# A change to a kernel

A Trainium2 kernel in raw Bass. Each change is traced through the code before it is run; then its result is given, and at the end why.

## The inputs

The reference program's inputs, by name, type and shape:

~~~text
L0_attn_x: float32 [4, 512, 256]
L0_attn_wq_codes: float32 [256, 2048]
L0_attn_wq_scales: float32 [8, 2048]
L0_attn_bq: float32 [2048]
L0_attn_wk_codes: float32 [256, 2048]
L0_attn_wk_scales: float32 [8, 2048]
L0_attn_bk: float32 [2048]
L0_attn_wv_codes: float32 [256, 2048]
L0_attn_wv_scales: float32 [8, 2048]
L0_attn_bv: float32 [2048]
L0_attn_wo_codes: float32 [2048, 256]
L0_attn_wo_scales: float32 [64, 256]
L0_attn_bo: float32 [256]
L0_ffn_W: float32 [256, 256]
L0_ffn_gate_w: float32 [8, 256]
L0_ffn_A: float32 [8, 16, 256]
L0_ffn_B: float32 [8, 256, 16]
L0_c: float32 [4, 256]
L0_wmod: float32 [256, 1536]
~~~

## The kernel

This version passes the check below. Parts that the changes do not touch are left out, as marked.

~~~python
import concourse.bass as bass
from concourse import mybir
from contextlib import ExitStack
def kernel_body(
    nc: bass.Bass,
    x: bass.AP,
    wq_codes: bass.AP,
    wq_scales: bass.AP,
    bq: bass.AP,
    wk_codes: bass.AP,
    wk_scales: bass.AP,
    bk: bass.AP,
# ... lines 13 to 25 left out
):
# ... lines 27 to 31 left out
    B, S, D = x.shape
    FEAT = wq_codes.shape[1]
    HD = 128
    P = 128
    PAIRS = FEAT // (2 * HD)
    PW = 2 * HD
    DC = D // P
    QT = S // P
# ... lines 40 to 42 left out
    SPP = SPB * B
    EXP, RANK = lora_a.shape[0], lora_a.shape[1]
    ER = EXP * RANK
    O = ffn_w.shape[0]
    LORA_ALPHA = 16.0
    EPS = 1e-5
    MODS = wmod.shape[1] // P
    SA, CA, GA, SB, CB, GB = (DC * i for i in range(6))
    NT = B * QT
    SCORE_SCALE = float(HD) ** -0.5
    assert D == 256 and S == 512 and ER == P and B == 4
    with ExitStack() as ctx:
        def sb(name, shape, dt=f32):
            return ctx.enter_context(nc.sbuf_tensor(name, shape, dt))
        def sem(name):
            return ctx.enter_context(nc.semaphore(name))
        ident = sb("ident", [P, P])
        x_nat = sb("x_nat", [P, NT, D])
        hT_hi = sb("hT_hi", [P, DC, B * S], f32r)
        hT_lo = sb("hT_lo", [P, DC, B * S], f32r)
# ... lines 63 to 75 stand in the diff
        v_lo = sb("v_lo", [P, 2, QT, PW], f32r)
        v32 = sb("v32", [P, 2, PW])
        prob = sb("prob", [P, QT, S])
        pT_hi = sb("pT_hi", [P, 2, QT, S], f32r)
        pT_lo = sb("pT_lo", [P, 2, QT, S], f32r)
        o_hi, o_lo = sb("o_hi", [P, S], f32r), sb("o_lo", [P, S], f32r)
        neg_max = sb("neg_max", [P, QT])
# ... lines 83 to 116 stand in the diff
        hot1 = sb("hot1", [P, QT, EXP])
# ... lines 118 to 125 stand in the diff
        score_ps = [bank("score0"), bank("score1")]
# ... lines 127 to 137 stand in the diff
        ln_step, ln_var, ln_rstd, z_ok = (sem(n) for n in ("ln_step", "ln_var", "ln_rstd", "z_ok"))
        h_tr, h_ev, h_hi, h_lo = (sem(n) for n in ("h_tr", "h_ev", "h_hi", "h_lo"))
        w_prod = {m: sem(f"w{m}_prod") for m in "qkvo"}
        wq_scaled = sem("wq_scaled")
        w_hi_ok = {m: sem(f"w{m}_hi_ok") for m in "qkvo"}
        w_ok = {m: sem(f"w{m}_ok") for m in "qkvo"}
        q_mm, q_hi_ok, q_ok = sem("q_mm"), sem("q_hi_ok"), sem("q_ok")
        k_mm, k_hi_ok, k_ok = sem("k_mm"), sem("k_hi_ok"), sem("k_ok")
        v_mm, v_hi_ok, v32_ok, v_ok = sem("v_mm"), sem("v_hi_ok"), sem("v32_ok"), sem("v_ok")
        s_mm, max_ok, exp_ok, inv_ok, prob_ok = (sem(n) for n in ("s_mm", "max_ok", "exp_ok", "inv_ok", "prob_ok"))
        p_tr, p_hi_ok, p_ok = sem("p_tr"), sem("p_hi_ok"), sem("p_ok")
        o_mm, o_hi_ok, o_ok = sem("o_mm"), sem("o_hi_ok"), sem("o_ok")
        y_mm, y_ok = sem("y_mm"), sem("y_ok")
        yg_ok, x1_tr, x1_ok, z2_tr, z2_ev = (sem(n) for n in ("yg_ok", "x1_tr", "x1_ok", "z2_tr", "z2_ev"))
        ag_mm, router_step, margin_ok, e2_ok, f_mm = (sem(n) for n in ("ag_mm", "router_step", "margin_ok", "e2_ok", "f_mm"))
        hw_ok, hw_tr, hwT_ok, res_t, res_ok = (sem(n) for n in ("hw_ok", "hw_tr", "hwT_ok", "res_t", "res_ok"))
        stored = [sem("stored0"), sem("stored1")]
# ... lines 155 to 160 stand in the diff
            return slice(b * S, (b + 1) * S)
        def ag_view(u):
            return (qv_ps, ky_ps)[u][:, 0:2 * (ER + EXP)].rearrange("p (t n) -> p t n", t=2)
# ... lines 164 to 177 stand in the diff
                    sp.dma_start(codes[m][:, :, :], rows[:, bass.ds(2 * p, 2), :]).then_inc(ld_w[m], 16)
# ... lines 179 to 185 left out
                for c in range(DC):
                    start = PW * p + c * NB * FEAT
                    src = bass.AP(SCALES[m].tensor, start, [[FEAT, NB], [0, BLK], [1, PW]])
# ... lines 189 to 202 stand in the diff
                    load_weights(m, p)
                sp.wait_ge(w_ok["o"], 2 * p)
                load_weights("o", p)
# ... lines 206 to 211 stand in the diff
                sp.dma_start(rows, res[:, i % 2]).then_inc(stored[i % 2], 16)
            for u in range(2):
                sp.wait_ge(stored[u], 16 * B)
        @block.gpsimd
        def _(pool):
            pool.memset(ident[:, :], 0.0).then_inc(ident_0, 1)
            pool.wait_ge(ident_0, 1)
            pool.affine_select(out=ident[:, :], in_=ident[:, :], compare_op=ALU.not_equal, fill=1.0,
                               base=0, pattern=[[-1, P]], channel_multiplier=1).then_inc(ident_ok, 1)
            pool.memset(minus_half[:, :], -0.5).then_inc(half_ok, 1)
            for e in range(EXP):
                pool.memset(iota8[:, :, e:e + 1], float(e)).then_inc(iota_ok, 1)
            pool.wait_ge(half_ok, 1)
            def inverse_std(i, par):
                pool.wait_ge(ln_var, i + 1)
                pool.tensor_tensor(rstd[:, par], var_eps[:, par], minus_half[:, :].to_broadcast([P, QT]),
                                   ALU.pow).then_inc(ln_rstd, 1)
# ... lines 229 to 235 left out
            def parts(m, p, j):
                if m == "v":
                    cut, done = (slice(None), slice(None), slice(None)), p
                elif m == "o":
                    cut, done = (slice(None), j, slice(None)), 2 * p + j
                else:
                    cut, done = (slice(None), slice(None), slice(j * HD, (j + 1) * HD)), 2 * p + j
                pool.wait_ge(w_prod[m], p + 1)
# ... lines 244 to 256 stand in the diff
                pool.tensor_tensor(v_lo[:, par, 2 * half:2 * half + 2, :], v32[:, :, :],
                                   v_hi[:, par, 2 * half:2 * half + 2, :].bitcast(f32), ALU.subtract).then_inc(v_ok, 1)
# ... lines 259 to 273 stand in the diff
                        if s < 6:
                            product("vqko"[s - 2], p + 1)
                        else:
                            pool.wait_ge(k_mm, n + 1)
                            parts("q", p + 1, s - 6)
                            parts("k", p + 1, s - 6)
                    if not (last and s >= SPP - SPB):
# ... lines 281 to 287 stand in the diff
            for b in range(B):
# ... lines 289 to 312 stand in the diff
                act.activation(q_hi[:, :], qv_ps[:, :], ACT.Identity, bias=bias_now[:, 0, j:j + 1]).then_inc(q_hi_ok, 1)
# ... lines 314 to 316 left out
            def v_high(count, par, half):
# ... lines 318 to 322 left out
                act.activation(v32[:, :, :], ps, ACT.Copy).then_inc(v32_ok, 1)
            def count_is_late(count):
                return not (isinstance(count, int) and count == 1)
# ... lines 326 to 335 stand in the diff
                    n = SPP * p + s
                    start, end = first and s == 0, last and s == SPP - 1
                    for i in range(QT):
                        act.wait_ge(max_ok, QT * n + i + 1)
                        if not start:
# ... lines 341 to 346 stand in the diff
                                       bias=bias_now[:, 2, (s - 1) % 2:(s - 1) % 2 + 1]).then_inc(o_hi_ok, 1)
                    def prob_high(i):
                        act.wait_ge(p_tr, QT * n + i + 1)
                        act.activation(pT_hi[:, s % 2, :, i * P:(i + 1) * P],
                                       tr_ps[i % 2][:, :].rearrange("p (k q) -> p k q", k=QT), ACT.Copy).then_inc(p_hi_ok, 1)
                    if s == 0 and not start:
                        act.wait_ge(o_hi_ok, n)
                    prob_high(0)
                    if s == 0:
                        act.activation(bias_now[:, 2], bias[:, 2, bass.ds(2 * p, 2)], ACT.Copy).then_inc(bias_ok, 1)
                        act.wait_ge(bias_ok, 2 * p + 2)
                    if not end:
                        q_high(n + 2, (s + 1) % 2)
                    prob_high(1)
# ... lines 361 to 366 stand in the diff
                            act.wait_ge(k_hi_ok, n + 2)
                        v_high(n + 3, (batch_of(s) + 1) % 2, s % 2)
                    if s == SPP - 2 and not last:
                        act.activation(bias_now[:, 0:2], bias[:, 0:2, bass.ds(2 * p + 2, 2)], ACT.Copy).then_inc(bias_ok, 1)
                        act.wait_ge(bias_ok, 2 * p + 3)
                    if s == 2 and not last:
                        scale_codes(p + 1)
            pair(0, first=True)
# ... lines 375 to 383 stand in the diff
                    if b >= 2:
                        act.wait_ge(f_mm, 2 * (b - 1))
                    act.activation(h2T[:, b % 2, c], tr_ps[c][:, :], ACT.Identity, bias=modT[:, SB + c, b:b + 1],
                                   scale=modT[:, CB + c, b:b + 1]).then_inc(z2_ev, 1)
                act.wait_ge(margin_ok, b + 1)
                act.activation(top[:, 4], top[:, 3], ACT.Exp).then_inc(e2_ok, 1)
                act.wait_ge(hw_tr, b + 1)
# ... lines 391 to 414 stand in the diff
                dve.wait_ge(ln_step, steps[0])
                for t in range(QT):
                    dve.bn_aggr(mv[:, par, t], stats[:, par, t]).then_inc(ln_step, 1)
# ... lines 418 to 434 stand in the diff
                link(dve.tensor_scalar(tmp[1], src, 0.0, 2.0, ALU.is_ge, ALU.mult))
# ... lines 436 to 459 stand in the diff
                                         op0=ALU.add, op1=ALU.subtract).then_inc(q_ok, 1)
# ... lines 461 to 468 left out
            def y_add(count, b, c, fresh):
                ps = (y_ps, ky_ps)[c]
                dve.wait_ge(y_mm, count)
                if fresh:
                    dve.tensor_copy(yT[:, c, tokens(b)], ps[:, :]).then_inc(y_ok, 1)
                else:
                    dve.tensor_tensor(yT[:, c, tokens(b)], ps[:, :], yT[:, c, tokens(b)], ALU.add).then_inc(y_ok, 1)
# ... lines 476 to 485 left out
            def pair(p, first=False, last=False):
# ... lines 487 to 492 stand in the diff
                                          negate=True).then_inc(max_ok, 1)
                    def inverse(i):
                        dve.wait_ge(exp_ok, QT * n + i + 1)
                        dve.reciprocal(inv_sum[:, i:i + 1], row_sum[:, i:i + 1]).then_inc(inv_ok, 1)
                    def prob_low(i):
                        dve.wait_ge(p_hi_ok, QT * n + i + 1)
                        dve.tensor_tensor(pT_lo[:, s % 2, :, i * P:(i + 1) * P],
# ... lines 500 to 505 stand in the diff
                    inverse(1)
# ... lines 507 to 512 stand in the diff
                    if not end:
                        q_low(n + 2, head_slice(p, s + 1))
                    prob_low(1)
                    if not end:
                        k_low(n + 2, head_slice(p, s + 1))
# ... lines 518 to 538 stand in the diff
                    t = b * QT + 2 * u
                    dve.tensor_tensor(x_nat[:, t:t + 2], score_ps[1][:, :].rearrange("p (t d) -> p t d", t=2),
                                      x_nat[:, t:t + 2], ALU.add).then_inc(x1_ok, 1)
# ... lines 542 to 547 stand in the diff
                chained[0] += 1
                ins.then_inc(router_step, 1)
# ... lines 550 to 583 left out
            def result(b):
                for u in range(2):
# ... lines 586 to 589 left out
                    dve.tensor_tensor(res[:, u], (o_ps, y_ps)[u][:, :].rearrange("p (t d) -> p t d", t=2),
# ... lines 591 to 597 stand in the diff
                router(b)
# ... lines 599 to 602 left out
        def _(pe):
            def three(dst, a, b_, first, last, group_check=True):
                (a_hi, a_lo), (b_hi, b_lo) = a, b_
                pe.matmul(dst, a_hi, b_hi, start=first, stop=False)
# ... lines 607 to 640 stand in the diff
                    ins = three(dst[:, :], (w_hi[m][cut], w_lo[m][cut]),
                                (hT_hi[:, c, tokens(b)], hT_lo[:, c, tokens(b)]), c == 0, c == DC - 1)
                return ins
            def project_v(b, half):
                for t in range(2):
                    first = b * S + (2 * half + t) * P
                    for c in range(DC):
                        cut = (slice(None), c, slice(first, first + P))
# ... lines 649 to 676 stand in the diff
                             kt == 0, kt == QT - 1)
# ... lines 678 to 680 left out
            def pair(p, first=False, last=False):
                for s in range(SPP):
# ... lines 683 to 690 left out
                    for i in range(QT):
# ... lines 692 to 696 left out
# ... lines 697 to 710 stand in the diff
                            ins = pe.transpose(tr_ps[i % 2][:, kt * P:(kt + 1) * P], prob[:, i, kt * P:(kt + 1) * P], ident[:, :])
                        ins.then_inc(p_tr, 1)
                    transpose_probs(0)
                    if not end:
                        if first:
                            pe.wait_ge(h_lo, DC * (batch_of(nxt) + 1 if nxt else B))
                        if s >= SPP - 1 or s == 0:
# ... lines 718 to 723 stand in the diff
                            pe.wait_ge(w_ok["k"], 2 * p + (3 if s else 2))
                        if not early:
                            pe.wait_ge(y_ok, DC * (n - 1))
# ... lines 727 to 736 left out
                    if not start:
# ... lines 738 to 740 left out
                        if not early:
                            pe.wait_ge(y_ok, DC * (n - 1) - 1)
                        out_project(0, prev % 2).then_inc(y_mm, 1)
# ... lines 744 to 751 stand in the diff
            pair(PAIRS - 1, last=True)
            N = SPP * PAIRS
            pe.wait_ge(p_ok, QT * N)
            pe.wait_ge(o_ok, N - 1)
# ... lines 756 to 765 stand in the diff
                        pe.wait_ge(x1_ok, 2 * b + u)
                    pe.wait_ge(yg_ok, DC * (b + 1))
                    for t in range(2):
                        for c in range(DC):
# ... lines 770 to 776 stand in the diff
# ... lines 777 to 830 left out
~~~

## The check

Each version is built for the chip and then run in the instruction-level simulator with its race detector on. The run must end, and the outputs must be finite and agree with the reference within bounds. A version can fail by a data race, a semaphore race, a deadlock, NaN or inf, wrong values, a read of memory that it has not written, or a refusal by the build. The simulator fills memory that was never written with NaN and refuses most reads of bytes that still belong to an earlier tile.

## Change 1, to the kernel above

~~~diff
--- before.py
+++ after.py
@@ -63,13 +63,13 @@
         hT32 = sb("hT32", [P, 2, S])
         z = sb("z", [P, 2, QT, D])
         yT = sb("yT", [P, DC, B * S])
-        wmod_sb = yT[:, :, :].rearrange("p c n -> p (c n)")[:, 0:DC * MODS * P].rearrange(
-            "p (c n) -> p c n", c=DC)
+        wmod_1 = yT[:, :, 0:(GA - SA) * P]
         w_hi = {m: sb(f"w{m}_hi", [P, 2, PW], f32r) for m in "qkvo"}
         w_lo = {m: sb(f"w{m}_lo", [P, 2, PW], f32r) for m in "qkvo"}
-        codes = {m: sb(f"w{m}_c", [P, 2, PW]) for m in "qkvo"}
-        scales = {m: sb(f"w{m}_s", [P, 2, PW]) for m in "qkvo"}
-        w32 = {m: sb(f"w{m}_32", [P, 2, PW]) for m in "qkvo"}
+        stage = sb("stage", [P, 12, 2 * PW])
+        def staged(i):
+            return {m: stage[:, i + 3 * "qkvo".index(m)].rearrange("p (c n) -> p c n", c=2) for m in "qkvo"}
+        codes, scales, w32 = staged(0), staged(1), staged(2)
         q_hi, q_lo = sb("q_hi", [P, S], f32r), sb("q_lo", [P, S], f32r)
         k_hi, k_lo = sb("k_hi", [P, S], f32r), sb("k_lo", [P, S], f32r)
         v_hi = sb("v_hi", [P, 2, QT, PW], f32r)
@@ -83,34 +83,38 @@
         row_sum = sb("row_sum", [P, QT])
         inv_sum = sb("inv_sum", [P, QT])
         NH = FEAT // P
-        VECS = 3 * NH + DC * B + DC
+        VECS = 3 * NH + DC
+        c_raw = sb("c_raw", [B * DC, P])
         vec_raw = sb("vec_raw", [VECS, P])
         vecT = sb("vecT", [P, VECS])
         bias = vecT[:, 0:3 * NH].rearrange("p (n h) -> p n h", n=3)
-        cT = vecT[:, 3 * NH:3 * NH + DC * B].rearrange("p (c b) -> p c b", c=DC)
-        bo_sb = vecT[:, 3 * NH + DC * B:VECS]
+        bo_sb = vecT[:, 3 * NH:VECS]
         bias_now = sb("bias_now", [P, 3, 2])
-        c_exp = sb("c_exp", [P, DC, B])
-        c_silu = sb("c_silu", [P, DC, B])
+        c_exp = sb("c_exp", [P, B * DC])
+        c_silu = sb("c_silu", [P, B * DC])
         modT = sb("modT", [P, MODS, B])
-        mod_t = sb("mod_t", [P, 2, DC, B])
         gb_row = sb("gb_row", [P, B, D])
         stats = sb("stats", [P, 2, QT, 6])
         mv = sb("mv", [P, 2, QT, 2])
         rstd = sb("rstd", [P, 2, QT])
         var_eps = sb("var_eps", [P, 2, QT])
         minus_half = sb("minus_half", [P, 1])
-        w_raw = prob[:, 0].rearrange("p (c d) -> p c d", c=O // P)
-        a_raw = prob[:, 1, 0:D]
-        g_raw = prob[0:EXP, 2, 0:D]
-        b_raw = prob[:, 3, 0:O].rearrange("p (c e r) -> p c e r", c=O // P, e=EXP)
+        MOD2 = (MODS - GA) * P
+        wmod_2 = stage[:, 0:4].rearrange("p i n -> p (i n)").rearrange("p (c n) -> p c n", c=DC)
+        w_raw = stage[:, 4].rearrange("p (c d) -> p c d", c=O // P)
+        a_raw = stage[:, 5, 0:D]
+        g_raw = stage[0:EXP, 5, D:2 * D]
+        b_raw = stage[:, 6, 0:O].rearrange("p (c e r) -> p c e r", c=O // P, e=EXP)
+        mod_row = stage[0:B, 7:9].rearrange("b i n -> b (i n)")
+        guard_t = stage[0:B, 9].rearrange("b (i n) -> b i n", i=2)
+        pick = stage[0:B, 10].rearrange("k (b n) -> k b n", b=B)
+        hw = stage[:, 4].rearrange("p (t n) -> p t n", n=ER)
+        hwT = stage[:, 5]
         wT = sb("wT", [P, DC, O])
         agT = sb("agT", [P, DC, ER + EXP])
         bT = sb("bT", [P, O])
         iota8 = sb("iota8", [P, QT, EXP])
         h2T = sb("h2T", [P, 2, DC, S])
-        c_wide = h2T[:, 0].rearrange("p c (b q) -> p c b q", b=B)
-        gb_t = h2T[:, :, :, :].rearrange("p i c s -> p (i c s)").rearrange("p (i b d) -> p i b d", i=2, b=B)
         logit = sb("logit", [P, QT, EXP])
         masked = sb("masked", [P, QT, EXP])
         cand = sb("cand", [P, QT, EXP])
@@ -118,8 +122,6 @@
         hot2 = sb("hot2", [P, QT, EXP])
         top = sb("top", [P, 8, QT])
         wmat = sb("wmat", [P, QT, EXP])
-        hw = w32["q"][:, :, :].rearrange("p c (t n) -> p (c t) n", n=ER)
-        hwT = w32["k"][:, :, :].rearrange("p c n -> p (c n)")
         res = hT32[:, :, :].rearrange("p i (t d) -> p i t d", t=2)
         def bank(name):
             return ctx.enter_context(nc.psum_tensor(name, [P, S], f32))
@@ -127,11 +129,13 @@
         tr_ps = [bank("tr0"), bank("tr1")]
         qv_ps, ky_ps, o_ps, y_ps = bank("qv"), bank("ky"), bank("o"), bank("y")
         ident_0, ident_ok, iota_ok, half_ok = (sem(n) for n in ("ident_0", "ident_ok", "iota_ok", "half_ok"))
-        ld_vec, vec_tr, vec_ok, ld_wmod, ld_ffn = (sem(n) for n in ("ld_vec", "vec_tr", "vec_ok", "ld_wmod", "ld_ffn"))
+        ld_c, c_tr, ld_vec, vec_tr, vec_ok, ld_wmod, ld_wmod2, ld_ffn = (
+            sem(n) for n in ("ld_c", "c_tr", "ld_vec", "vec_tr", "vec_ok", "ld_wmod", "ld_wmod2", "ld_ffn"))
         ld_x = [sem(f"ld_x{b}") for b in range(B)]
         ld_w = {m: sem(f"ld_w{m}") for m in "qkvo"}
-        c_exped, silu_step, mod_mm, mod_ev, mod_ok, gbb_mm, gbb_ok = (
-            sem(n) for n in ("c_exped", "silu_step", "mod_mm", "mod_ev", "mod_ok", "gbb_mm", "gbb_ok"))
+        c_exped, silu_step, mod_mm, mod_ok = (sem(n) for n in ("c_exped", "silu_step", "mod_mm", "mod_ok"))
+        mod2_mm, mod2_ev, pick_ok, ga_ok, gb_ok, mod2_tr, gbb_mm, gbb_ok = (
+            sem(n) for n in ("mod2_mm", "mod2_ev", "pick_ok", "ga_ok", "gb_ok", "mod2_tr", "gbb_mm", "gbb_ok"))
         silu_ok = sem("silu_ok")
         bias_ok = sem("bias_ok")
         ffn_tr, ffn_ev = sem("ffn_tr"), sem("ffn_ev")
@@ -155,6 +159,7 @@
         CODES = dict(q=wq_codes, k=wk_codes, v=wv_codes, o=wo_codes)
         SCALES = dict(q=wq_scales, k=wk_scales, v=wv_scales, o=wo_scales)
         LDW = 16 * 3
+        INPUT_AT = {1: 2, 3: 3}
         def batch_of(s):
             return (s % SPP) // SPB
         def tokens(b):
@@ -164,14 +169,10 @@
         block = ctx.enter_context(nc.Block())
         @block.sync
         def _(sp):
-            for i, vec in enumerate((bq, bk, bv)):
-                sp.dma_start(vec_raw[i * NH:(i + 1) * NH, :], vec.rearrange("(h p) -> h p", p=P)).then_inc(ld_vec, 16)
-            for c in range(DC):
-                at = 3 * NH + c * B
-                sp.dma_start(vec_raw[at:at + B, :], cond[:, c * P:(c + 1) * P]).then_inc(ld_vec, 16)
-            sp.dma_start(vec_raw[VECS - DC:VECS, :], bo.rearrange("(c p) -> c p", p=P)).then_inc(ld_vec, 16)
+            sp.dma_start(c_raw[:, :], cond.rearrange("b (c p) -> (b c) p", p=P)).then_inc(ld_c, 16)
             sp.dma_start(x_nat[:, 0:QT], x[0].rearrange("(t p) d -> p t d", p=P)).then_inc(ld_x[0], 16)
-            sp.dma_start(wmod_sb, wmod.rearrange("(c p) n -> p c n", p=P)).then_inc(ld_wmod, 16)
+            cols = wmod.rearrange("(c p) n -> p c n", p=P)
+            sp.dma_start(wmod_1, cols[:, :, 0:GA * P]).then_inc(ld_wmod, 16)
             def load_weights(m, p):
                 if m == "o":
                     rows = CODES[m].rearrange("(h p) d -> p h d", p=P)
@@ -189,14 +190,11 @@
                     sp.dma_start(scales[m][:, c], src).then_inc(ld_w[m], 16)
             for m in "qkv":
                 load_weights(m, 0)
+            for i, vec in enumerate((bq, bk, bv, bo)):
+                sp.dma_start(vec_raw[i * NH:min((i + 1) * NH, VECS), :], vec.rearrange("(h p) -> h p", p=P)).then_inc(ld_vec, 16)
             for b in range(1, B):
                 sp.dma_start(x_nat[:, b * QT:(b + 1) * QT], x[b].rearrange("(t p) d -> p t d", p=P)).then_inc(ld_x[b], 16)
             load_weights("o", 0)
-            sp.dma_start(w_raw[:, :, :], ffn_w.rearrange("(c p) d -> p c d", p=P)).then_inc(ld_ffn, 16)
-            sp.dma_start(a_raw[:, :], lora_a.rearrange("e r d -> (e r) d")).then_inc(ld_ffn, 16)
-            sp.dma_start(g_raw[:, :], gate_w).then_inc(ld_ffn, 16)
-            for c in range(O // P):
-                sp.dma_start(b_raw[:, c], lora_b[:, c * P:(c + 1) * P, :].rearrange("e p r -> p e r")).then_inc(ld_ffn, 16)
             def next_pair(p):
                 for m in "vqk":
                     sp.wait_ge(w_ok[m], (1 if m == "v" else 2) * p)
@@ -206,6 +204,14 @@
             next_pair(1)
             with sp.Fori(2, PAIRS) as p:
                 next_pair(p)
+            for m in "vqk":
+                sp.wait_ge(w_ok[m], (1 if m == "v" else 2) * PAIRS)
+            sp.dma_start(wmod_2, cols[:, :, GA * P:MODS * P]).then_inc(ld_wmod2, 16)
+            sp.dma_start(w_raw, ffn_w.rearrange("(c p) d -> p c d", p=P)).then_inc(ld_ffn, 16)
+            sp.dma_start(a_raw, lora_a.rearrange("e r d -> (e r) d")).then_inc(ld_ffn, 16)
+            sp.dma_start(g_raw, gate_w).then_inc(ld_ffn, 16)
+            for c in range(O // P):
+                sp.dma_start(b_raw[:, c], lora_b[:, c * P:(c + 1) * P, :].rearrange("e p r -> p e r")).then_inc(ld_ffn, 16)
             for i in range(2 * B):
                 sp.wait_ge(res_ok, i + 1)
                 rows = out[i // 2, (i % 2) * 2 * P:(i % 2 + 1) * 2 * P, :].rearrange("(t p) d -> p t d", p=P)
@@ -244,13 +250,17 @@
                 pool.tensor_tensor(w_hi[m][cut], codes[m][cut], scales[m][cut], ALU.mult).then_inc(w_hi_ok[m], 1)
                 pool.wait_ge(w_hi_ok[m], done + 1)
                 pool.tensor_tensor(w_lo[m][cut], w32[m][cut], w_hi[m][cut].bitcast(f32), ALU.subtract).then_inc(w_ok[m], 1)
+            def input_lo(b):
+                for c in range(DC):
+                    pool.wait_ge(h_hi, DC * b + c + 1)
+                    pool.tensor_tensor(hT_lo[:, c, tokens(b)], hT32[:, c], hT_hi[:, c, tokens(b)].bitcast(f32),
+                                       ALU.subtract).then_inc(h_lo, 1)
             inverse_std(0, 0)
-            for m in "qkv":
+            for m in "qv":
                 product(m, 0)
                 for j in range(1 if m == "v" else 2):
                     parts(m, 0, j)
-            for b in range(1, B):
-                inverse_std(b, b % 2)
+            inverse_std(1, 1)
             def v_low(count, par, half):
                 pool.wait_ge(v_hi_ok, count)
                 pool.wait_ge(v32_ok, count)
@@ -259,15 +269,19 @@
             v_low(1, 0, 0)
             v_low(2, 0, 1)
             product("o", 0)
-            def pair(p, last=False):
+            def pair(p, first=False, last=False):
                 for s in range(SPP):
                     n = SPP * p + s
                     for i in range(QT):
                         pool.wait_ge(inv_ok, QT * n + i + 1)
                         pool.tensor_tensor(prob[:, i], prob[:, i], inv_sum[:, i:i + 1].to_broadcast([P, S]),
                                            ALU.mult).then_inc(prob_ok, 1)
+                    if first and s in INPUT_AT:
+                        inverse_std(INPUT_AT[s], INPUT_AT[s] % 2)
+                    if first and s - 1 in INPUT_AT:
+                        input_lo(INPUT_AT[s - 1])
                     if s < 2:
-                        if not (isinstance(p, int) and p == 0):
+                        if not first:
                             pool.wait_ge(y_mm, DC * (n - 1))
                         parts("o", p, s)
                     elif not last:
@@ -281,7 +295,7 @@
                         v_low(n + 3, (batch_of(s) + 1) % 2, s % 2)
                     if s == 5 and not last:
                         parts("v", p + 1, 0)
-            pair(0)
+            pair(0, first=True)
             with pool.Fori(1, PAIRS - 1) as p:
                 pair(p)
             pair(PAIRS - 1, last=True)
@@ -289,24 +303,28 @@
                 inverse_std(B + b, b % 2)
         @block.scalar
         def _(act):
-            act.wait_ge(vec_ok, 1)
-            act.activation(c_exp[:, :, :], cT[:, :, :], ACT.Exp, scale=-1.0).then_inc(c_exped, 1)
-            act.wait_ge(mod_mm, 1)
-            act.activation(modT[:, :, :], y_ps[:, 0:MODS * B].rearrange("p (j b) -> p j b", b=B), ACT.Copy).then_inc(mod_ev, 1)
+            act.wait_ge(c_tr, 1)
+            act.activation(c_exp[:, :], o_ps[:, 0:B * DC], ACT.Exp, scale=-1.0).then_inc(c_exped, 1)
             def scale_codes(p):
                 act.wait_ge(ld_w["q"], LDW * (p + 1))
                 act.activation(codes["q"][:, :, :], codes["q"][:, :, :], ACT.Copy, scale=SCORE_SCALE).then_inc(wq_scaled, 1)
             scale_codes(0)
+            act.wait_ge(mod_mm, 1)
+            act.activation(modT[:, SA:SA + DC], ky_ps[:, 0:DC * B].rearrange("p (j b) -> p j b", b=B), ACT.Copy).then_inc(mod_ok, 1)
+            act.activation(modT[:, CA:CA + DC], ky_ps[:, DC * B:2 * DC * B].rearrange("p (j b) -> p j b", b=B), ACT.Copy,
+                           bias=1.0).then_inc(mod_ok, 1)
+            act.wait_ge(mod_ok, 2)
+            def input_high(b, c, banks):
+                act.wait_ge(h_tr, DC * b + c + 1)
+                if b:
+                    act.wait_ge(h_lo, DC * (b - 1) + c + 1)
+                for dst, done in ((hT32[:, c], h_ev), (hT_hi[:, c, tokens(b)], h_hi)):
+                    act.activation(dst, banks[c][:, :], ACT.Identity, bias=modT[:, SA + c, b:b + 1],
+                                   scale=modT[:, CA + c, b:b + 1]).then_inc(done, 1)
+            for c in range(DC):
+                input_high(0, c, tr_ps)
             act.wait_ge(vec_ok, 2)
             act.activation(bias_now[:, 0:2], bias[:, 0:2, 0:2], ACT.Copy).then_inc(bias_ok, 1)
-            act.wait_ge(mod_ok, 1)
-            for i in range(B * DC):
-                b, c = i // DC, i % DC
-                act.wait_ge(h_tr, i + 1)
-                if i >= 2:
-                    act.wait_ge(h_lo, i - 1)
-                act.activation(hT32[:, i % 2], tr_ps[i % 2][:, :], ACT.Identity, bias=modT[:, SA + c, b:b + 1],
-                               scale=modT[:, CA + c, b:b + 1]).then_inc(h_ev, 1)
             act.wait_ge(bias_ok, 1)
             def q_high(count, j):
                 act.wait_ge(q_mm, count)
@@ -326,10 +344,6 @@
             q_high(1, 0)
             k_high(1, 0)
             v_high(1, 0, 0)
-            act.wait_ge(ffn_tr, 1)
-            act.activation(wT[:, :, :], score_ps[0][:, :].rearrange("p (c o) -> p c o", c=DC), ACT.Copy).then_inc(ffn_ev, 1)
-            act.activation(agT[:, :, :], score_ps[1][:, 0:DC * (ER + EXP)].rearrange("p (c o) -> p c o", c=DC), ACT.Copy).then_inc(ffn_ev, 1)
-            act.activation(bT[:, :], o_ps[:, 0:O], ACT.Copy).then_inc(ffn_ev, 1)
             v_high(2, 0, 1)
             def pair(p, first=False, last=False):
                 for s in range(SPP):
@@ -341,6 +355,11 @@
                             act.wait_ge(p_tr, QT * (n - 1) + i + 1)
                         act.activation(prob[:, i], score_ps[i % 2][:, :], ACT.Exp, bias=neg_max[:, i:i + 1],
                                        accum_out=row_sum[:, i:i + 1]).then_inc(exp_ok, 1)
+                        if first and s - 1 in INPUT_AT and i < DC:
+                            input_high(INPUT_AT[s - 1], i, tr_ps)
+                    if start:
+                        for c in range(DC):
+                            input_high(1, c, (o_ps, y_ps))
                     if not start:
                         act.wait_ge(o_mm, n)
                         act.activation(o_hi[:, :], o_ps[:, :], ACT.Identity,
@@ -361,6 +380,10 @@
                     if not end:
                         k_high(n + 2, (s + 1) % 2)
                     prob_high(2)
+                    if end:
+                        for i in range(2):
+                            act.wait_ge(mod2_mm, i + 1)
+                            act.activation(mod_row[:, i * S:(i + 1) * S], (qv_ps, ky_ps)[i][0:B, :], ACT.Copy).then_inc(mod2_ev, 1)
                     prob_high(3)
                     if not (last and s >= SPP - SPB):
                         if s == SPP - 2:
@@ -375,9 +398,22 @@
             with act.Fori(1, PAIRS - 1) as p:
                 pair(p)
             pair(PAIRS - 1, last=True)
+            act.wait_ge(mod2_tr, 1)
+            for k, add in ((GA, 0.0), (SB, 0.0), (CB, 1.0)):
+                at = (k - GA) * B
+                act.activation(modT[:, k:k + DC], qv_ps[:, at:at + DC * B].rearrange("p (j b) -> p j b", b=B), ACT.Copy,
+                               bias=add).then_inc(mod_ok, 1)
+            for i in range(2):
+                act.wait_ge(gbb_mm, i + 1)
+                act.activation(gb_row[:, 2 * i:2 * i + 2], score_ps[i][:, :].rearrange("p (b d) -> p b d", b=2), ACT.Copy).then_inc(gbb_ok, 1)
             act.wait_ge(o_mm, SPP * PAIRS)
             act.activation(o_hi[:, :], o_ps[:, :], ACT.Identity,
                            bias=bias_now[:, 2, 1:2]).then_inc(o_hi_ok, 1)
+            act.wait_ge(ffn_tr, 1)
+            act.activation(wT[:, :, :], tr_ps[0][:, :].rearrange("p (c o) -> p c o", c=DC), ACT.Copy).then_inc(ffn_ev, 1)
+            act.activation(agT[:, :, :], tr_ps[1][:, 0:DC * (ER + EXP)].rearrange("p (c o) -> p c o", c=DC), ACT.Copy).then_inc(ffn_ev, 1)
+            act.activation(bT[:, :], qv_ps[:, 0:O], ACT.Copy).then_inc(ffn_ev, 1)
+            act.wait_ge(mod_ok, 5)
             for b in range(B):
                 for c in range(DC):
                     act.wait_ge(z2_tr, DC * b + c + 1)
@@ -391,24 +427,18 @@
                 act.activation(hwT[:, :], score_ps[0][:, :], ACT.Copy).then_inc(hwT_ok, 1)
         @block.vector
         def _(dve):
-            dve.wait_ge(vec_tr, 1)
-            dve.tensor_copy(vecT[:, NH:VECS], o_ps[:, NH:VECS]).then_inc(vec_ok, 1)
-            dve.tensor_scalar(vecT[:, 0:NH], o_ps[:, 0:NH], SCORE_SCALE, None, ALU.mult).then_inc(vec_ok, 1)
             dve.wait_ge(c_exped, 1)
-            dve.tensor_scalar(c_exp[:, :, :], c_exp[:, :, :], 1.0, None, ALU.add).then_inc(silu_step, 1)
+            dve.tensor_scalar(c_exp[:, :], c_exp[:, :], 1.0, None, ALU.add).then_inc(silu_step, 1)
             dve.wait_ge(silu_step, 1)
-            dve.reciprocal(c_exp[:, :, :], c_exp[:, :, :]).then_inc(silu_step, 1)
+            dve.reciprocal(c_exp[:, :], c_exp[:, :]).then_inc(silu_step, 1)
             dve.wait_ge(silu_step, 2)
-            dve.tensor_tensor(c_silu[:, :, :], c_exp[:, :, :], cT[:, :, :], ALU.mult).then_inc(silu_ok, 1)
-            dve.wait_ge(silu_ok, 1)
-            dve.tensor_copy(c_wide[:, :, :, :].rearrange("p c b q -> p (c b) q"),
-                            c_silu[:, :, :].rearrange("p c b -> p (c b)").unsqueeze(2).to_broadcast([P, DC * B, P])).then_inc(silu_ok, 1)
+            dve.tensor_tensor(c_silu[:, :], c_exp[:, :], o_ps[:, 0:B * DC], ALU.mult).then_inc(silu_ok, 1)
             steps = [0]
             def link(ins):
                 steps[0] += 1
                 ins.then_inc(ln_step, 1)
                 dve.wait_ge(ln_step, steps[0])
-            def normalise(i, b, par):
+            def statistics(b, par):
                 for t in range(QT):
                     dve.bn_stats(stats[:, par, t], x_nat[:, b * QT + t]).then_inc(ln_step, 1)
                 steps[0] += QT
@@ -418,17 +448,16 @@
                 steps[0] += QT
                 dve.wait_ge(ln_step, steps[0])
                 dve.tensor_scalar(var_eps[:, par], mv[:, par, :, 1], EPS, None, ALU.add).then_inc(ln_var, 1)
+            def normalise(i, b, par):
                 dve.wait_ge(ln_rstd, i + 1)
                 for t in range(QT):
                     dve.tensor_scalar(z[:, par, t], x_nat[:, b * QT + t], mv[:, par, t, 0:1], rstd[:, par, t:t + 1],
                                       ALU.subtract, ALU.mult).then_inc(z_ok, 1)
-            def h_parts(i):
-                b, c = i // DC, i % DC
-                dve.wait_ge(h_ev, i + 1)
-                dve.tensor_copy(hT_hi[:, c, tokens(b)], hT32[:, i % 2]).then_inc(h_hi, 1)
-                dve.wait_ge(h_hi, i + 1)
-                dve.tensor_tensor(hT_lo[:, c, tokens(b)], hT32[:, i % 2], hT_hi[:, c, tokens(b)].bitcast(f32),
-                                  ALU.subtract).then_inc(h_lo, 1)
+            def input_lo(b):
+                for c in range(DC):
+                    dve.wait_ge(h_hi, DC * b + c + 1)
+                    dve.tensor_tensor(hT_lo[:, c, tokens(b)], hT32[:, c], hT_hi[:, c, tokens(b)].bitcast(f32),
+                                      ALU.subtract).then_inc(h_lo, 1)
             def magnitude_guard(dst, src, tmp, done):
                 link(dve.tensor_scalar(tmp[0], src, -1.0, None, ALU.mult))
                 link(dve.scalar_tensor_tensor(out=tmp[0], in0=tmp[0], scalar=0.25, in1=src, op0=ALU.max, op1=ALU.max))
@@ -436,24 +465,20 @@
                 dve.scalar_tensor_tensor(out=dst, in0=tmp[1], scalar=-1.0, in1=tmp[0], op0=ALU.add,
                                          op1=ALU.mult).then_inc(done, 1)
             dve.wait_ge(ld_x[0], 16)
+            statistics(0, 0)
             normalise(0, 0, 0)
-            dve.wait_ge(mod_ev, 1)
-            for k in (CA, CB):
-                link(dve.tensor_scalar(modT[:, k:k + DC], modT[:, k:k + DC], 1.0, None, ALU.add))
-            magnitude_guard(modT[:, GA:GA + DC], modT[:, GA:GA + DC], [mod_t[:, i] for i in range(2)], mod_ok)
-            h_parts(0)
-            h_parts(1)
-            dve.wait_ge(gbb_mm, 1)
-            link(dve.tensor_copy(gb_row[:, 0:2], qv_ps[:, :].rearrange("p (b d) -> p b d", b=2)))
-            link(dve.tensor_copy(gb_row[:, 2:4], ky_ps[:, :].rearrange("p (b d) -> p b d", b=2)))
-            magnitude_guard(gb_row[:, :, :], gb_row[:, :, :], [gb_t[:, i] for i in range(2)], gbb_ok)
-            for b in range(1, B):
-                dve.wait_ge(ld_x[b], 16)
-                if b >= 2:
-                    dve.wait_ge(h_tr, DC * (b - 1))
-                normalise(b, b, b % 2)
-                h_parts(DC * b)
-                h_parts(DC * b + 1)
+            dve.wait_ge(ld_w["k"], LDW)
+            wk = (codes["k"], scales["k"], w32["k"])
+            dve.tensor_tensor(wk[2], wk[0], wk[1], ALU.mult).then_inc(w_prod["k"], 1)
+            dve.tensor_tensor(w_hi["k"][:, :, :], wk[0], wk[1], ALU.mult).then_inc(w_hi_ok["k"], 2)
+            dve.wait_ge(w_prod["k"], 1)
+            dve.wait_ge(w_hi_ok["k"], 2)
+            dve.tensor_tensor(w_lo["k"][:, :, :], wk[2], w_hi["k"][:, :, :].bitcast(f32), ALU.subtract).then_inc(w_ok["k"], 2)
+            input_lo(0)
+            dve.wait_ge(vec_tr, 1)
+            dve.tensor_copy(vecT[:, NH:VECS], y_ps[:, NH:VECS]).then_inc(vec_ok, 1)
+            dve.tensor_scalar(vecT[:, 0:NH], y_ps[:, 0:NH], SCORE_SCALE, None, ALU.mult).then_inc(vec_ok, 1)
+            dve.wait_ge(vec_ok, 2)
             def q_low(count, head):
                 dve.wait_ge(q_hi_ok, count)
                 dve.scalar_tensor_tensor(out=q_lo[:, :], in0=qv_ps[:, :], scalar=bias[:, 0, head], in1=q_hi[:, :].bitcast(f32),
@@ -487,6 +512,9 @@
                 for s in range(SPP):
                     n = SPP * p + s
                     start, end = first and s == 0, last and s == SPP - 1
+                    if start:
+                        dve.wait_ge(ld_x[1], 16)
+                        statistics(1, 1)
                     def maximum(i):
                         dve.wait_ge(s_mm, QT * n + i + 1)
                         dve.tensor_reduce(neg_max[:, i:i + 1], score_ps[i % 2][:, :], AX.X, ALU.max,
@@ -500,6 +528,8 @@
                                           tr_ps[i % 2][:, :].rearrange("p (k q) -> p k q", k=QT),
                                           pT_hi[:, s % 2, :, i * P:(i + 1) * P].bitcast(f32), ALU.subtract).then_inc(p_ok, 1)
                     maximum(0)
+                    if not (first and s < 2):
+                        y_add(DC * (n - 1), batch_of(s - 2), 1, first and s % 2 == 0)
                     maximum(1)
                     inverse(0)
                     maximum(2)
@@ -507,6 +537,13 @@
                     maximum(3)
                     inverse(2)
                     inverse(3)
+                    if start:
+                        normalise(1, 1, 1)
+                        input_lo(1)
+                    if first and s in INPUT_AT:
+                        b = INPUT_AT[s]
+                        dve.wait_ge(ld_x[b], 16)
+                        statistics(b, b % 2)
                     if not start:
                         o_low(n, head_slice(p, s - 1))
                     prob_low(0)
@@ -518,21 +555,35 @@
                     prob_low(2)
                     prob_low(3)
                     if not start:
-                        for c in range(DC):
-                            y_add(DC * (n - 1) + c + 1, batch_of(s - 1), c, first and s % 2 == 1)
+                        y_add(DC * (n - 1) + 1, batch_of(s - 1), 0, first and s % 2 == 1)
+                    if first and s in INPUT_AT:
+                        b = INPUT_AT[s]
+                        normalise(b, b, b % 2)
             pair(0, first=True)
             with dve.Fori(1, PAIRS - 1) as p:
                 pair(p)
             pair(PAIRS - 1, last=True)
             N = SPP * PAIRS
+            y_add(DC * (N - 1), B - 1, 1, False)
+            dve.tensor_copy(pick, ident[0:B, 0:B].unsqueeze(2).to_broadcast([B, B, P])).then_inc(pick_ok, 1)
+            dve.wait_ge(mod2_ev, 2)
+            magnitude_guard(mod_row[:, 0:D], mod_row[:, 0:D], [guard_t[:, i] for i in range(2)], ga_ok)
+            dve.wait_ge(ga_ok, 1)
+            at = (GB - GA) * P
+            magnitude_guard(mod_row[:, at:at + D], mod_row[:, at:at + D], [guard_t[:, i] for i in range(2)], gb_ok)
+            def gated(b):
+                for c in range(DC):
+                    dve.tensor_scalar(yT[:, c, tokens(b)], yT[:, c, tokens(b)], bo_sb[:, c:c + 1],
+                                      modT[:, GA + c, b:b + 1], ALU.add, ALU.mult).then_inc(yg_ok, 1)
             o_low(N, slice(FEAT // P - 1, FEAT // P))
+            dve.wait_ge(mod_ok, 3)
+            dve.wait_ge(y_ok, DC * (N - 2))
+            for b in range(B - 1):
+                gated(b)
             for c in range(DC):
                 y_add(DC * (N - 1) + c + 1, B - 1, c, False)
             dve.wait_ge(y_ok, DC * N)
-            for b in range(B):
-                for c in range(DC):
-                    dve.tensor_scalar(yT[:, c, tokens(b)], yT[:, c, tokens(b)], bo_sb[:, c:c + 1],
-                                      modT[:, GA + c, b:b + 1], ALU.add, ALU.mult).then_inc(yg_ok, 1)
+            gated(B - 1)
             def ffn_input(b):
                 for u in range(2):
                     dve.wait_ge(x1_tr, 2 * b + u + 1)
@@ -542,6 +593,7 @@
                 dve.wait_ge(x1_ok, 2 * (b + 1))
                 if b >= 2:
                     dve.wait_ge(z2_tr, DC * (b - 1))
+                statistics(b, b % 2)
                 normalise(B + b, b, b % 2)
             chained = [0]
             def chain(ins):
@@ -591,7 +643,7 @@
                                       gb_row[:, b:b + 1].to_broadcast([P, 2, D]), ALU.mult).then_inc(res_t, 1)
                     dve.wait_ge(res_t, i + 1)
                     dve.tensor_tensor(res[:, u], res[:, u], x_nat[:, 2 * i:2 * i + 2], ALU.add).then_inc(res_ok, 1)
-            dve.wait_ge(gbb_ok, 1)
+            dve.wait_ge(gbb_ok, 2)
             dve.wait_ge(iota_ok, EXP)
             ffn_input(0)
             for b in range(B):
@@ -607,34 +659,25 @@
                 pe.matmul(dst, a_hi, b_lo, start=False, stop=False)
                 return pe.matmul(dst, a_lo, b_hi, start=False, stop=last)
             pe.wait_ge(ident_ok, 1)
-            pe.wait_ge(ld_vec, 16 * (3 + DC + 1))
-            pe.transpose(o_ps[:, 0:VECS], vec_raw[:, :], ident[0:VECS, 0:VECS]).then_inc(vec_tr, 1)
+            pe.wait_ge(ld_c, 16)
+            pe.transpose(o_ps[:, 0:B * DC], c_raw[:, :], ident[0:B * DC, 0:B * DC]).then_inc(c_tr, 1)
             pe.wait_ge(ld_wmod, 16)
-            pe.wait_ge(silu_ok, 2)
-            for j in range(MODS):
+            pe.wait_ge(silu_ok, 1)
+            silu = c_silu[:, :].rearrange("p (b c) -> p c b", c=DC)
+            for j in range(SA, GA):
                 for c in range(DC):
-                    ins = pe.matmul(y_ps[:, j * B:(j + 1) * B], wmod_sb[:, c, j * P:(j + 1) * P], c_silu[:, c],
+                    ins = pe.matmul(ky_ps[:, j * B:(j + 1) * B], wmod_1[:, c, j * P:(j + 1) * P], silu[:, c],
                                     start=(c == 0), stop=(c == DC - 1))
             ins.then_inc(mod_mm, 1)
-            def transpose_input(b):
+            def transpose_input(b, banks):
+                pe.wait_ge(z_ok, QT * (b + 1))
                 for c in range(DC):
-                    i = DC * b + c
-                    if c == 0:
-                        pe.wait_ge(z_ok, QT * (b + 1))
-                    if i >= 2:
-                        pe.wait_ge(h_ev, i - 1)
                     for t in range(QT):
-                        ins = pe.transpose(tr_ps[c][:, t * P:(t + 1) * P], z[:, b % 2, t, c * P:(c + 1) * P], ident[:, :])
+                        ins = pe.transpose(banks[c][:, t * P:(t + 1) * P], z[:, b % 2, t, c * P:(c + 1) * P], ident[:, :])
                     ins.then_inc(h_tr, 1)
-            transpose_input(0)
-            for b in range(B):
-                ps = (qv_ps, ky_ps)[b // 2]
-                for c in range(DC):
-                    ins = pe.matmul(ps[:, (b % 2) * D:(b % 2 + 1) * D], c_wide[:, c, b, :], wmod_sb[:, c, GB * P:GB * P + D],
-                                    start=(c == 0), stop=(c == DC - 1))
-            ins.then_inc(gbb_mm, 1)
-            for b in range(1, B):
-                transpose_input(b)
+            transpose_input(0, tr_ps)
+            pe.wait_ge(ld_vec, 16 * 4)
+            pe.transpose(y_ps[:, 0:VECS], vec_raw[:, :], ident[0:VECS, 0:VECS]).then_inc(vec_tr, 1)
             def project(dst, m, j, b):
                 for c in range(DC):
                     cut = (slice(None), c, slice(j * HD, (j + 1) * HD))
@@ -649,28 +692,17 @@
                         ins = three(qv_ps[:, t * PW:(t + 1) * PW], (hT_hi[cut], hT_lo[cut]),
                                     (w_hi["v"][:, c], w_lo["v"][:, c]), c == 0, c == DC - 1)
                 return ins
-            pe.wait_ge(gbb_ok, 1)
             pe.wait_ge(h_lo, DC)
             pe.wait_ge(w_ok["q"], 1)
             project(qv_ps, "q", 0, 0).then_inc(q_mm, 1)
             pe.wait_ge(w_ok["k"], 1)
+            pe.wait_ge(mod_ok, 2)
             project(ky_ps, "k", 0, 0).then_inc(k_mm, 1)
             pe.wait_ge(w_ok["v"], 1)
             pe.wait_ge(q_ok, 1)
             project_v(0, 0).then_inc(v_mm, 1)
-            pe.wait_ge(ld_ffn, 16 * (3 + O // P))
-            for c in range(DC):
-                for r in range(O // P):
-                    pe.transpose(score_ps[0][:, c * O + r * P:c * O + (r + 1) * P], w_raw[:, r, c * P:(c + 1) * P], ident[:, :])
-                at = c * (ER + EXP)
-                pe.transpose(score_ps[1][:, at:at + ER], a_raw[:, c * P:(c + 1) * P], ident[:, :])
-                pe.transpose(score_ps[1][:, at + ER:at + ER + EXP], g_raw[:, c * P:(c + 1) * P], ident[0:EXP, 0:EXP])
-            for r in range(O // P):
-                ins = pe.transpose(o_ps[:, r * P:(r + 1) * P], b_raw[:, r].rearrange("p e r -> p (e r)"), ident[:, :])
-            ins.then_inc(ffn_tr, 1)
             pe.wait_ge(v32_ok, 1)
             project_v(0, 1).then_inc(v_mm, 1)
-            pe.wait_ge(ffn_ev, 3)
             def weighted(par_step, vpar, j, kt):
                 cut = (slice(None), vpar, kt, slice(j * HD, (j + 1) * HD))
                 return three(o_ps[:, :], (v_hi[cut], v_lo[cut]), (pT_hi[:, par_step, kt], pT_lo[:, par_step, kt]),
@@ -697,14 +729,21 @@
                         if not start:
                             if i == 0:
                                 pe.wait_ge(p_ok, QT * n)
+                                if first and s == 1:
+                                    pe.wait_ge(h_hi, DC * 2)
                                 pe.wait_ge(v_ok, n + s % 2)
                                 if not early:
                                     pe.wait_ge(o_ok, n - 1)
                             ins = weighted((s - 1) % 2, batch_of(prev) % 2, prev % 2, i)
                             if i == QT - 1:
                                 ins.then_inc(o_mm, 1)
+                    if start:
+                        pe.wait_ge(vec_ok, 2)
+                        transpose_input(1, (o_ps, y_ps))
                     def transpose_probs(i):
                         pe.wait_ge(prob_ok, QT * n + i + 1)
+                        if first and s - 1 in INPUT_AT and i < DC:
+                            pe.wait_ge(h_hi, DC * INPUT_AT[s - 1] + i + 1)
                         if not (start and i < 2):
                             pe.wait_ge(p_ok, QT * n + i - 1)
                         for kt in range(QT):
@@ -718,6 +757,15 @@
                             pe.wait_ge(w_ok["q"], 2 * p + (3 if s else 2))
                         pe.wait_ge(v32_ok, n + 2)
                         project(qv_ps, "q", nxt % 2, batch_of(nxt)).then_inc(q_mm, 1)
+                    if end:
+                        pe.wait_ge(ld_wmod2, 16)
+                        pe.wait_ge(v32_ok, n + 1)
+                        pe.wait_ge(y_ok, DC * (n - 1))
+                        for i in range(2):
+                            for c in range(DC):
+                                ins = pe.matmul((qv_ps, ky_ps)[i][0:B, :], silu[:, c], wmod_2[:, c, i * S:(i + 1) * S],
+                                                start=(c == 0), stop=(c == DC - 1))
+                            ins.then_inc(mod2_mm, 1)
                     transpose_probs(1)
                     if not end:
                         if s >= SPP - 1 or s == 0:
@@ -744,8 +792,11 @@
                         if not end:
                             pe.wait_ge(k_ok, n + 2)
                         else:
-                            pe.wait_ge(y_ok, DC * (n - 1))
+                            pe.wait_ge(mod2_ev, 2)
                         out_project(1, prev % 2).then_inc(y_mm, 1)
+                    if first and s in INPUT_AT:
+                        pe.wait_ge(p_ok, QT * (n + 1))
+                        transpose_input(INPUT_AT[s], tr_ps)
             pair(0, first=True)
             with pe.Fori(1, PAIRS - 1) as p:
                 pair(p)
@@ -756,10 +807,34 @@
             for kt in range(QT):
                 ins = weighted((N - 1) % 2, (B - 1) % 2, 1, kt)
             ins.then_inc(o_mm, 1)
+            pe.wait_ge(ga_ok, 1)
+            for j in range(GB - GA):
+                ins = pe.transpose(qv_ps[:, j * B:(j + 1) * B], mod_row[:, j * P:(j + 1) * P], ident[0:B, 0:B])
+            ins.then_inc(mod2_tr, 1)
+            pe.wait_ge(gb_ok, 1)
+            pe.wait_ge(pick_ok, 1)
+            at = (GB - GA) * P
+            pe.wait_ge(exp_ok, QT * N)
+            for b in range(B):
+                ins = pe.matmul(score_ps[b // 2][:, (b % 2) * D:(b % 2 + 1) * D], pick[:, b], mod_row[:, at:at + D],
+                                start=True, stop=True)
+                if b % 2:
+                    ins.then_inc(gbb_mm, 1)
             pe.wait_ge(o_ok, N)
             pe.wait_ge(y_ok, DC * (N - 1))
             for c in range(DC):
                 out_project(c, 1).then_inc(y_mm, 1)
+            pe.wait_ge(ld_ffn, 16 * (3 + O // P))
+            pe.wait_ge(mod_ok, 5)
+            for c in range(DC):
+                for r in range(O // P):
+                    pe.transpose(tr_ps[0][:, c * O + r * P:c * O + (r + 1) * P], w_raw[:, r, c * P:(c + 1) * P], ident[:, :])
+                at = c * (ER + EXP)
+                pe.transpose(tr_ps[1][:, at:at + ER], a_raw[:, c * P:(c + 1) * P], ident[:, :])
+                pe.transpose(tr_ps[1][:, at + ER:at + ER + EXP], g_raw[:, c * P:(c + 1) * P], ident[0:EXP, 0:EXP])
+            for r in range(O // P):
+                ins = pe.transpose(qv_ps[:, r * P:(r + 1) * P], b_raw[:, r].rearrange("p e r -> p (e r)"), ident[:, :])
+            ins.then_inc(ffn_tr, 1)
             def rows_of_y(b):
                 for u in range(2):
                     if 2 * b + u >= 1:
@@ -770,7 +845,9 @@
                             first = b * S + (2 * u + t) * P
                             ins = pe.transpose(score_ps[1][:, t * D + c * P:t * D + (c + 1) * P], yT[:, c, first:first + P], ident[:, :])
                     ins.then_inc(x1_tr, 1)
+            pe.wait_ge(gbb_ok, 2)
             rows_of_y(0)
+            pe.wait_ge(ffn_ev, 3)
             for b in range(B):
                 pe.wait_ge(z_ok, QT * (B + b + 1))
                 for c in range(DC):
~~~

### Trace

1. Hunks in order.
 - `wmod_sb` becomes `wmod_1` in `yT`. The twelve code, scale and w32 tensors become `stage[P,12,512]`.
 - `c_raw` is new, `VECS` shrinks and `mod_t` goes. `wmod_2`, `w_raw`, `a_raw`, `g_raw`, `b_raw`, `mod_row`, `guard_t`, `pick`, `hw`, `hwT` become slices of `stage`.
 - Semaphores: `ld_c`, `c_tr`, `ld_wmod2`, `mod2_*`, `pick_ok`, `ga_ok`, `gb_ok` added; `INPUT_AT` added.
 - Sync: loads reordered; wmod part 2 and the FFN loads go after the last `next_pair`.
 - Pool: `input_lo`, inverse_std in steps 1 and 3; weight k of pair 0 leaves.
 - Scalar: `input_high` makes hT32 and hT_hi; mod2 evacuation; FFN evacuation in the tail.
 - Vector: weight k of pair 0, `statistics`/`normalise` split, `y_add` for c=1 one step late, guards and `gated` in the tail.
 - PE: short modulation, inputs 1 to 3 inside pair 0, mod2 matmuls at `end`, FFN transposes in the tail.

2. Shapes. With DC=2: SA..GB = 0,2,4,6,8,10, MODS=12. `wmod_1` is 512 columns per c. `wmod_2` is 2×1024 = 2048 = four slots of 512. `mod_row` is 1024 = two slots. `pick` is 4×128. `cond` as `(b c) p` gives 8 rows, and `silu` regroups `(b c)` to `c b`. `stage` replaces equal bytes; growth is small. All fit.

3. Stage overlap: is any slot still live when reloaded? Slots are q 0-2, k 3-5, v 6-8, o 9-11. Sync waits w_ok v at PAIRS, q and k at 2·PAIRS before writing slots 0 to 6. For k, Vector adds 2 at pair 0 and Pool 2 per later pair, so 2·PAIRS is met in pair PAIRS-2, step 7. `mod_row` (7, 8) is written after mod2_mm, which follows ld_wmod2 and so w_ok v. `guard_t` and `pick` (9, 10) follow the last pair's o weights, consumed by PE before the y_mm Vector waits on. Closed.

4. Setup. c_tr → Exp from o_ps → c_exped → Vector's product, with one PSUM input → silu_ok → PE. Modulation fills ky_ps columns 0 to 15; later starts clear bits, not data, as the Trainium skill's PSUM page states. Scalar adds 1 to CA through Copy's bias, mod_ok reaches 2, and PE waits that before k's projection. The vector transpose uses y_ps; PE waits `vec_ok, 2` before input 1 overwrites it.

5. Weight k on Vector: three operations, with waits on w_prod 1 and w_hi_ok 2 before the subtraction. Increments of 2 match Pool's later `done + 1` = 3 at pair 1. Pool's first increment for k comes in step 4, after Vector's inv_ok, so the two engines' increments are ordered.

6. Can pair 0 step 0 stall? Pool passes q and v, then waits ln_var 2 for `inverse_std(1, 1)`. Vector reaches `statistics(1, 1)` after q/k evacuation; the printed needs do not involve that Pool call. Vector then does maxima and inverses, `normalise(1, 1, 1)` (z_ok 8), PE transposes to o_ps and y_ps (h_tr 4), Scalar evacuates (h_hi 4), Vector finishes h_lo 4. Scalar has issued all four exps first, so inverse(3) is satisfiable. No cycle. At step 1 PE waits `h_hi, DC * 2` before weighted writes o_ps.

7. Input 2: step 1 statistics (ln_var 3), Pool's inverse after its four prob products, normalise at step end (z_ok 12), PE after p_ok 8 into tr_ps. Step 2: Scalar's input_high after exps 0 and 1, with h_lo 3 and 4 protecting hT32; `transpose_probs(i)` waits h_hi 5+i. Input 3 repeats in steps 3 and 4. z slot reuse: normalise(2) follows Vector's h_hi 2, which follows h_tr 2. h_lo gains Pool's increments only after p_ok 8 from Vector, which follows h_lo 4. Ordered.

8. Who holds PE until Pool's hT_lo is ready? The q wait is `DC * (batch_of(nxt) + 1 if nxt else B)`: step 3 needs 6 and step 5 needs 8, both provided one step earlier. V runs further ahead: v_high's `(batch_of(s) + 1) % 2` shows step 2 projects batch 2, needing h_lo 6 in the same step. The printed step 2 wait is only 4, and prob_ok precedes Pool's input_lo. The waits before that projection lie in left-out lines 727 to 736, so this cannot be closed from print. With a wait of 6 there, Pool's input_lo needs only h_hi, so no cycle arises.

9. Late y_add. Step n writes c=0 of step n-1 at y_mm 2n-1, and c=1 at 2n. Vector takes c=0 at `DC * (n - 1) + 1` in step n and c=1 in step n+1 at `DC * (n' - 1)` with batch_of(s'-2). y_ok order stays c0, c1, c0, c1. PE's y_ps wait 2n-3 is c0 of n-2; ky's 2n-2 is c1 of n-2, taken after maximum(0) of step n, before PE needs it. `fresh`: odd s for c=0, even s for c=1; both name head 0 of pair 0. Closed.

10. End step, n=N-1. qv_ps: v32_ok N equals two early plus N-2 later projections, and scores of this step depend on the last q/k evacuation. ky_ps: y_ok 2(N-2) covers c1 of N-3. Scalar copies rows 0:4 after prob_high(2); `mod2_ev, 2` precedes out_project(1) into ky_ps. PE's mod2 precedes transpose_probs(1), so Scalar cannot block it.

11. Tail. Vector: c1 of N-2, pick, guards → ga_ok, gb_ok. PE: six transposes to qv_ps → mod_ok 3 to 5; pick matmuls after exp_ok QT·N. Scalar evacuates both, then o_hi; Vector's o_low(N) → o_ok N → PE's final projections. No wait points backwards. The guard on columns 768 on is disjoint from transposed columns 0 to 767. `gated(0..2)` waits y_ok 2(N-2), finishing all steps before batch 3's. FFN transposes use tr_ps after p_ok QT·N and qv_ps after mod_ok 5. score_ps[1] is rewritten after gbb_ok 2. ky_ps in the router follows z_ok of ffn_input, itself after the last y_add. hw and hwT overwrite slots 4 and 5 after the router's matmuls.

12. Weighing. No printed line yields a fault. The riskiest new access is PE's v projection reading Pool's hT_lo in step 2; its wait is left out, and lacking one there it would be a data race. The next riskiest, o_ps and y_ps lent to input 1, is closed by `pe.wait_ge(h_hi, DC * 2)`. The forecast is a pass, with a data race as the main remaining risk.

Verdict before the run: it passes the check (chance of passing: 72 in 100).

### Result

The version read memory that it had not written, or went out of bounds.

~~~text
RuntimeError: Attempt to read data for sbuf tensor yT (id: 12) accessed memory that's uninitialized
~~~

## Trying a fix

The message names only `yT`, read before it was written; it gives no address. Heads alternate within each batch, so pair 0, step 6 is head 0 of batch 3. Its c=1 result is now added two steps later, at s=0 of pair 1. There `y_add(DC * (n - 1), batch_of(s - 2), 1, first and s % 2 == 0)` has n=8 and `batch_of(-2)` = 3, but `first` is false, so it reads `yT[:, 1, tokens(3)]`. The copies at s=2, 4 and 6 wrote only batches 0 to 2, and `wmod_1` covers only batch 0's columns. That late call sets off the fault; step 9 wrongly closed it. The c=0 copies at s=1, 3, 5 and 7 cover all batches. A repair must supply a first value; because pair 1 shares its body with later pairs in `dve.Fori`, zeroing that slice once beforehand fits.

~~~diff
--- before.py
+++ after.py
@@ -480,4 +480,5 @@
             dve.tensor_scalar(vecT[:, 0:NH], y_ps[:, 0:NH], SCORE_SCALE, None, ALU.mult).then_inc(vec_ok, 1)
             dve.wait_ge(vec_ok, 2)
+            link(dve.memset(yT[:, 1, tokens(B - 1)], 0.0))
             def q_low(count, head):
                 dve.wait_ge(q_hi_ok, count)
~~~

The first c=1 addition for batch 3 then reads zeros and stores the projection unchanged. The slice is columns 1536 to 2047, disjoint from `wmod_1` in columns 0 to 511. `link` counts one more `ln_step` and waits for it, so the zeros precede every later addition, and later `statistics` calls use the raised count. No space is added. The main remaining risk is a later fault, which the first fault could have hidden. Chance of passing: 82 in 100.

The patched version passed the check.

The run confirms that, with the slice zeroed first, the check ends without the uninitialized read and with outputs within bounds; the patched version was not run on a chip. The patch cures the fault and keeps the late c=1 addition. It adds one Vector write and a wait for it before the first `q_low`. The left-out wait feared in the forecast raised no fault in this run.

## Why change 1 failed

The deciding rule comes from the code: an accumulator's first write must copy, or meet a zero. Before the change, both c of step 6 were added at s = 7 of pair 0 with `first and s % 2 == 1`, so both copied. On a chip (not run) the sum would include whatever SBUF held, so values would be wrong unless it happened to be zero.

The trace in hindsight. Step 9 went wrong. It said "`fresh`: odd s for c=0, even s for c=1; both name head 0 of pair 0. Closed." The parity was checked, but not that the delayed add still falls inside a call with `first` true. For c=1 the delay is two steps, so pair 0 reaches only `batch_of(5)` = 2. Running the loop by hand to s = 7 and then to s = 0 of pair 1, where `batch_of(s)` wraps through `s % SPP`, would have shown it. The semaphore counts of step 9, 2n-3 and 2n-2, recount correctly.

Step 12's "No printed line yields a fault" falls with it. The race left open in step 8 is no shown fault: the patched version leaves those lines alone and passed.

To carry over. When a change delays an accumulation past the end of a peeled first iteration, check for every destination that its first write still falls where the `first` flag is true and so copies, or that it meets a zero written beforehand; here the last batch is the one that wraps into the next pair.
